# A change to a kernel

A Trainium2 kernel in Tile for eight cores. Each change is traced through the code before it is run; then its result is given, and at the end why.

## The inputs

From the reference program:

~~~python
kernel_name = 'mk_seq_preln_d1_jaxref_r4_55715e'
~~~

The reference program's inputs, by name, type and shape, before any split over the cores:

~~~text
L0_attn_x: bfloat16 [16, 512, 256]
L0_attn_ln0_w: bfloat16 [256]
L0_attn_ln0_b: bfloat16 [256]
L0_attn_ln1_w: bfloat16 [4, 256]
L0_attn_ln1_b: bfloat16 [4, 256]
L0_attn_ln2_w: bfloat16 [4, 256]
L0_attn_ln2_b: bfloat16 [4, 256]
L0_attn_time_decay: bfloat16 [4, 256]
L0_attn_time_first: bfloat16 [4, 256]
L0_attn_tmk: bfloat16 [4, 256]
L0_attn_tmv: bfloat16 [4, 256]
L0_attn_tmr: bfloat16 [4, 256]
L0_attn_Wk: bfloat16 [4, 256, 256]
L0_attn_Wv: bfloat16 [4, 256, 256]
L0_attn_Wr: bfloat16 [4, 256, 256]
L0_attn_Wo: bfloat16 [4, 256, 256]
L0_attn_cmk: bfloat16 [4, 256]
L0_attn_cmr: bfloat16 [4, 256]
L0_attn_Wck: bfloat16 [4, 1024, 256]
L0_attn_Wcv: bfloat16 [4, 256, 1024]
L0_attn_Wcr: bfloat16 [4, 256, 256]
L0_ffn_Wc: bfloat16 [256, 32, 4]
L0_ffn_bc: bfloat16 [32, 4]
L0_ffn_W1: bfloat16 [32, 4, 256, 32]
L0_ffn_b1: bfloat16 [32, 4, 32]
L0_ffn_W2: bfloat16 [32, 4, 256, 32]
L0_ffn_b2: bfloat16 [32, 4, 256]
~~~

## The kernel

This version passes the check below.

~~~python
from concourse import mybir
import concourse.bass as bass
F32 = mybir.dt.float32
BF = mybir.dt.bfloat16
F16 = mybir.dt.float16
A = mybir.AluOpType
AF = mybir.ActivationFunctionType
L, T, C, FF, NB = 4, 512, 256, 1024, 2
EPS = 1e-5
P0 = -12000.0
BIG = 1e30
LN16 = 2.772588722239781
RMIN = -36.0
def input_shard_spec():
    return {"L0_attn_x": (("core_a", "core_b", "hbm"), None, None)}
def kernel(tc, ins, outs):
    from contextlib import ExitStack
    with ExitStack() as st:
        _build(tc, ins, outs, st)
def _build(tc, ins, outs, st):
    nc = tc.nc
    v, g, s, pe = nc.vector, nc.gpsimd, nc.scalar, nc.tensor
    out = outs[0]
    ins = {k: a[tuple(slice(None) for _ in a.shape)] for k, a in ins.items()}
    out = out[:, :, :]
    X = {k[len("L0_attn_"):]: a for k, a in ins.items() if k.startswith("L0_attn_")}
    M = {k[len("L0_ffn_"):]: a for k, a in ins.items() if k.startswith("L0_ffn_")}
    cst = st.enter_context(tc.sbuf_pool(name="cst", bufs=1))
    wk = st.enter_context(tc.sbuf_pool(name="wk", bufs=2))
    psA = st.enter_context(tc.psum_pool(name="psA", bufs=4))
    psF = st.enter_context(tc.psum_pool(name="psF", bufs=4))
    def pa(dt=F32, name="pa"):
        return psA.tile([128, 512 if dt is F32 else 1024], dt, name=name, tag="pa")
    def pf(dt=F32, name="pf"):
        return psF.tile([128, 512 if dt is F32 else 1024], dt, name=name, tag="pf")
    s.preload_act_table_set("natural_log_exp_and_others")
    x0 = [cst.tile([128, 4, C], BF, name=f"x0_{b}") for b in range(NB)]
    lnw0 = cst.tile([128, C], BF, name="lnw0")
    lnb0 = cst.tile([128, C], BF, name="lnb0")
    PN = ["ln1_w", "ln1_b", "ln2_w", "ln2_b", "time_decay", "time_first", "tmk", "tmv", "tmr", "cmk", "cmr"]
    prow = cst.tile([44, C], BF, name="prow")
    WS = {"Wk": (256, 256), "Wv": (256, 256), "Wr": (256, 256), "Wo": (256, 256), "Wck": (1024, 256),
          "Wcr": (256, 256), "Wcv": (256, 1024)}
    MIXN = {"Wk": "tmk", "Wv": "tmv", "Wr": "tmr", "Wcr": "cmr"}
    W, FT = {}, {}
    def load_w(n, l):
        rows, cols = WS[n]
        t = wk.tile([128, cols // 128, rows], BF, name="w" + n, tag="raw" if n in MIXN else "w" + n,
                    bufs=4 if n in MIXN else 2)
        W[n, l] = t
        nc.sync.dma_start_transpose(out=t[:], in_=X[n][l])
    for b in range(NB):
        nc.sync.dma_start(out=x0[b][:], in_=X["x"][b].rearrange("(i p) c -> p i c", p=128))
        if b == 0:
            for i, n in enumerate(PN):
                nc.scalar.dma_start(out=prow[4 * i:4 * i + 4, :], in_=X[n])
            nc.scalar.dma_start(out=lnw0[:], in_=X["ln0_w"].partition_broadcast(128))
            nc.scalar.dma_start(out=lnb0[:], in_=X["ln0_b"].partition_broadcast(128))
            for n in ("Wk", "Wv", "Wr"):
                load_w(n, 0)
    for n in ("Wo", "Wcr", "Wck", "Wcv"):
        load_w(n, 0)
    def w_(n, l, kt, lo, hi):
        return W[n, l][:, kt, lo:hi]
    def fold(n, l, engs):
        ft_ = "fA" if n in ("Wk", "Wv") else "fB"
        if n in ("Wk", "Wr"):
            FT[ft_] = wk.tile([128, 2, 2, 2, 256], F16, name=ft_, tag=ft_, bufs=2)
        t = FT[ft_][:, 0 if n in ("Wk", "Wr") else 1]
        raw = W[n, l]
        k = 0
        for ab, pr_ in ((0, par), (1, par1m)):
            for ct in range(2):
                e = engs[k % len(engs)]
                k += 1
                sc = pr_(MIXN[n], l, ct)
                if e is s:
                    s.activation(t[:, ab, ct, :], raw[:, ct, :], AF.Copy, scale=sc)
                else:
                    e.tensor_scalar(t[:, ab, ct, :], raw[:, ct, :], sc, 0.0, A.mult, A.add)
        W[n, l] = t
    w1 = cst.tile([128, 2, 128, 32], BF, name="w1")
    w2t = cst.tile([128, 32, 256], BF, name="w2t")
    wc = cst.tile([128, 2, 128], BF, name="wc")
    b2n = cst.tile([128, 256], BF, name="b2n")
    b2p = cst.tile([128, 8, 32], BF, name="b2p")
    LB = cst.tile([3, 128], BF, name="LB")
    RT = cst.tile([3, 512], BF, name="RT")
    b1n = cst.tile([32, 128], BF, name="b1n")
    b1T = cst.tile([128, 32], F32, name="b1T")
    B1X = cst.tile([128, 32, 4, 16], BF, name="B1X")
    def moe_loads():
        for dh in range(2):
            nc.sync.dma_start(out=w1[:, dh], in_=M["W1"].rearrange("e s (p h) f -> h p (e s) f", h=2)[dh])
        nc.sync.dma_start(out=wc[:], in_=M["Wc"].rearrange("(h p) e s -> p h (e s)", p=128))
        nc.sync.dma_start(out=b2n[:], in_=M["b2"].rearrange("e s d -> (e s) d"))
        nc.sync.dma_start(out=b1n[:], in_=M["b1"].rearrange("e s f -> (e s f)").rearrange("(j q) -> j q", q=128))
        g.tensor_copy(b2p[:], b2n[:].rearrange("p (q k) -> p k q", k=8))
    def moe_w2(q):
        w2 = wk.tile([128, 8, 8, 32], BF, name="w2", tag="yi", bufs=1)
        for e4 in range(4):
            nc.sync.dma_start(out=w2[32 * e4:32 * e4 + 32],
                              in_=M["W2"][8 * q:8 * q + 8].rearrange("e s (p h) f -> s p e h f", h=8)[e4])
        v.transpose(w2t[:, q * 8:q * 8 + 8, :].rearrange("p a b -> p (a b)"), w2[:].rearrange("p a b c -> p (a b c)"))
    def moe_consts():
        tief = wk.tile([1, 512], F32, name="tief", tag="yi", bufs=1)
        tieh = wk.tile([1, 512], BF, name="tieh", tag="ga", bufs=2)
        tiel = wk.tile([1, 512], BF, name="tiel", tag="gb", bufs=2)
        g.memset(LB[:], 1.0)
        nc.sync.dma_start(out=LB[0:1], in_=M["bc"].rearrange("e s -> (e s)").unsqueeze(0))
        g.iota(tief[:].rearrange("p (a b) -> p a b", b=32), pattern=[[0, 16], [1, 32]], base=0, channel_multiplier=0,
               allow_small_or_imprecise_dtypes=True)
        g.tensor_scalar(tief[:], tief[:], 1e-6 / 31.0, 0.0, A.mult, A.add)
        g.tensor_copy(tieh[:], tief[:])
        g.tensor_tensor(tiel[:], tief[:], tieh[:], A.subtract)
        g.memset(RT[:], 1.0)
        nc.sync.dma_start(out=RT[1:2], in_=tieh[:])
        nc.sync.dma_start(out=RT[2:3], in_=tiel[:])
        b1p = pf(BF)
        pe.transpose(b1p[:, 0:32], b1n[:], idb[0:32, 0:32])
        v.tensor_copy(b1T[:], b1p[:, 0:32])
        gneg = cst.tile([128, 4], F32, name="gneg")
        g.tensor_scalar(gneg[:], gm[:], BIG, -BIG, A.mult, A.add)
        for e in range(4):
            bq = cst.tile([128, 32], F32, name="bq", tag=f"bq{e}")
            g.tensor_scalar(bq[:], b1T[:], gm[:, e:e + 1], gneg[:, e:e + 1], A.mult, A.add)
            g.tensor_copy(B1X[:, :, e, :], bq[:].unsqueeze(2).to_broadcast([128, 32, 16]))
    def ident(dt, val, name):
        t = cst.tile([128, 128], dt, name=name)
        g.memset(t[:], 0.0)
        g.affine_select(out=t[:], in_=t[:], compare_op=A.not_equal, fill=val, base=0, pattern=[[-1, 128]],
                        channel_multiplier=1)
        return t
    idb = ident(BF, 1.0, "idb")
    idp = ident(F16, 1.0, "idp")
    idn = ident(F16, -1.0, "idn")
    gm = cst.tile([128, 4], F32, name="gm")
    g.memset(gm[:], 1.0)
    g.affine_select(out=gm[:], in_=gm[:], compare_op=A.is_ge, fill=0.0, base=0, pattern=[[-32, 4]], channel_multiplier=1)
    g.affine_select(out=gm[:], in_=gm[:], compare_op=A.is_ge, fill=0.0, base=31, pattern=[[32, 4]], channel_multiplier=-1)
    ln16 = cst.tile([128, 1], F32, name="ln16")
    g.memset(ln16[:], LN16)
    one = cst.tile([128, 1], F32, name="one")
    g.memset(one[:], 1.0)
    epsc = cst.tile([128, 1], F32, name="epsc")
    g.memset(epsc[:], EPS)
    rmn = cst.tile([128, 1], F32, name="rmn")
    g.memset(rmn[:], -RMIN)
    pps = pf(BF)
    for ct in range(2):
        pe.transpose(pps[:, ct * 64:ct * 64 + 44], prow[:, ct * 128:ct * 128 + 128], idb[0:44, 0:44])
    prm = cst.tile([128, 2, 44], F32, name="prm")
    v.tensor_copy(prm[:], pps[:, 0:128].rearrange("p (a b) -> p a b", b=64)[:, :, 0:44])
    def par(n, l, ct):
        i = PN.index(n) * 4 + l
        return prm[:, ct, i:i + 1]
    prm2 = cst.tile([128, 2, 20], F32, name="prm2")
    v.tensor_scalar(prm2[:], prm[:, :, 24:44], -1.0, 1.0, A.mult, A.add)
    wdec = cst.tile([128, 2, 4], F32, name="wdec")
    s.activation(wdec[:], prm[:, :, 16:20], AF.Exp)
    v.tensor_scalar(wdec[:], wdec[:], -1.0, None, A.mult)
    def par1m(n, l, ct):
        i = (PN.index(n) - 6) * 4 + l
        return prm2[:, ct, i:i + 1]
    xr = [cst.tile([128, 4, C], F32, name=f"xr{b}") for b in range(NB)]
    hA = [cst.tile([128, 2, 513], F16, name=f"hA{b}") for b in range(NB)]
    hF = [cst.tile([128, 2, 513], F16, name=f"hF{b}") for b in range(NB)]
    ppT = [[cst.tile([128, 513], F16, name=f"pp{b}{o}") for o in range(2)] for b in range(NB)]
    aaT = [[cst.tile([128, 513], F16, name=f"aa{b}{o}") for o in range(2)] for b in range(NB)]
    bbT = [[cst.tile([128, 513], F16, name=f"bb{b}{o}") for o in range(2)] for b in range(NB)]
    for b in range(NB):
        g.memset(hA[b][:, :, 0:1], 0.0)
        g.memset(hF[b][:, :, 0:1], 0.0)
        for o in range(2):
            g.memset(ppT[b][o][:, 0:1], P0)
            g.memset(aaT[b][o][:, 0:1], 0.0)
            g.memset(bbT[b][o][:, 0:1], 0.0)
    def stats(src, b):
        st6 = wk.tile([128, 4, 6], F32, name="st6", tag=f"st6{b}")
        mv = wk.tile([128, 4, 2], F32, name="mv", tag=f"mv{b}")
        for i in range(4):
            v.bn_stats(st6[:, i, :], src[:, i, :])
            v.bn_aggr(mv[:, i, :], st6[:, i, :])
        rs = wk.tile([128, 4], F32, name="rs", tag=f"rs{b}")
        s.activation(rs[:], mv[:, :, 1], AF.Ln, bias=epsc[:])
        s.activation(rs[:], rs[:], AF.Exp, scale=-0.5)
        return mv, rs
    def norm16(src, b):
        mv, rs = stats(src, b)
        z = wk.tile([128, 4, C], F16, name="z", tag=f"z{b}", bufs=1)
        for i in range(4):
            v.tensor_scalar(z[:, i, :], src[:, i, :], mv[:, i, 0:1], rs[:, i:i + 1], A.subtract, A.mult)
        return z
    def to_cm(z, pool):
        pz = pool(F16)
        pzv = pz[:].rearrange("p (c t) -> p c t", c=2)
        for ct in range(2):
            for i in range(4):
                pe.transpose(pzv[:, ct, i * 128:(i + 1) * 128], z[:, i, ct * 128:(ct + 1) * 128], idp[:])
        return pzv
    def ln_cm(src, b, h, wn, bn, l, pool):
        z = norm16(src, b)
        pz = to_cm(z, pool)
        for ct in range(2):
            s.activation(h[:, ct, 1:513], pz[:, ct, :], AF.Identity, scale=par(wn, l, ct), bias=par(bn, l, ct))
    def mix(h, b, n, l, tag):
        xk = wk.tile([128, 2, T], F16, name="xk", tag=f"xk{tag}{b}", bufs=1)
        for ct in range(2):
            ga = wk.tile([128, T], F16, name="ga", tag="ga")
            gb = wk.tile([128, T], F16, name="gb", tag="gb")
            g.tensor_scalar(ga[:], h[:, ct, 0:512], par1m(n, l, ct), 0.0, A.mult, A.add)
            v.tensor_scalar(gb[:], h[:, ct, 1:513], par(n, l, ct), None, A.mult)
            v.tensor_tensor(xk[:, ct, :], ga[:], gb[:], A.add)
        return xk
    def init(b):
        mv, rs = stats(x0[b], b)
        t1 = wk.tile([128, 4], F32, name="t1i", tag=f"t1i{b}")
        t2 = wk.tile([128, 4], F32, name="t2i", tag=f"t2i{b}")
        cb = wk.tile([128, 4], F32, name="cbi", tag=f"cbi{b}")
        g.tensor_tensor(t1[:], rs[:], rs[:], A.mult)
        g.tensor_tensor(t1[:], t1[:], mv[:, :, 1], A.mult)
        s.activation(t1[:], t1[:], AF.Ln, bias=epsc[:])
        s.activation(t2[:], t1[:], AF.Exp, scale=-0.5)
        g.tensor_tensor(cb[:], t2[:], rs[:], A.mult)
        y = wk.tile([128, 4, C], F32, name="yi", tag="yi", bufs=1)
        for i in range(4):
            v.tensor_scalar(y[:, i, :], x0[b][:, i, :], mv[:, i, 0:1], cb[:, i:i + 1], A.subtract, A.mult)
        v.tensor_tensor(y[:], y[:], lnw0[:].unsqueeze(1).to_broadcast([128, 4, C]), A.mult)
        v.tensor_tensor(xr[b][:], y[:], lnb0[:].unsqueeze(1).to_broadcast([128, 4, C]), A.add)
    def attn(b, l):
        h = hA[b]
        ln_cm(xr[b], b, h, "ln1_w", "ln1_b", l, pa)
        yield
        rw = wk.tile([128, 2, T], F16, name="rw", tag=f"rw{b}", bufs=1)
        yield
        def proj(n, ot):
            p = pa()
            f = W[n, l]
            for ab in range(2):
                for ct in range(2):
                    pe.matmul(p[:], f[:, ab, ct, ot * 128:ot * 128 + 128], h[:, ct, 1 - ab:513 - ab],
                              start=(ab + ct == 0), stop=(ab + ct == 2))
            return p
        for ot in range(2):
            pp, aa, bb = ppT[b][ot], aaT[b][ot], bbT[b][ot]
            wd = wdec[:, ot, l:l + 1]
            kp = proj("Wk", ot)
            v.tensor_tensor_scan(pp[:, 1:513], wd.to_broadcast([128, 512]), kp[:], P0, A.add, A.max)
            yield
            pe.matmul(kp[:], idn[:], pp[:, 1:513], start=False, stop=True, skip_group_check=True)
            e2b = wk.tile([128, T], F16, name="e2b", tag=f"e2b{b}", bufs=2)
            s.activation(e2b[:], kp[:], AF.Exp)
            r1 = pa()
            pe.matmul(r1[:], idp[:], pp[:, 0:512], start=True, stop=False)
            pe.matmul(r1[:], idn[:], pp[:, 1:513], start=False, stop=True)
            e1b = wk.tile([128, T], F32, name="e1b", tag=f"e1b{b}", bufs=2)
            s.activation(e1b[:], r1[:], AF.Exp, bias=wd)
            vp = proj("Wv", ot)
            v16 = wk.tile([128, T], F16, name="v16", tag=f"v16{b}", bufs=2)
            s.activation(v16[:], vp[:], AF.Copy)
            yield
            v.tensor_tensor_scan(bb[:, 1:512], e1b[:, 0:511], e2b[:, 0:511], 0.0, A.mult, A.add)
            e2v = wk.tile([128, T], F16, name="e2v", tag=f"e2v{b}", bufs=2)
            v.tensor_tensor(e2v[:], e2b[:], v16[:], A.mult)
            pe.matmul(kp[:], idp[:], pp[:, 1:513], start=False, stop=False, skip_group_check=True)
            pe.matmul(kp[:], idn[:], pp[:, 0:512], start=False, stop=True, skip_group_check=True)
            y16 = wk.tile([128, T], F16, name="y16", tag=f"t1{b}", bufs=2)
            s.activation(y16[:], kp[:], AF.Relu, bias=par("time_first", l, ot))
            pe.matmul(kp[:], idn[:], y16[:], start=False, stop=True, skip_group_check=True)
            E1 = wk.tile([128, T], F16, name="E1", tag=f"E1{b}", bufs=2)
            E2 = wk.tile([128, T], F16, name="E2", tag=f"E2{b}", bufs=2)
            s.activation(E1[:], y16[:], AF.Exp, scale=-1.0)
            s.activation(E2[:], kp[:], AF.Exp, bias=par("time_first", l, ot))
            yield
            v.tensor_tensor_scan(aa[:, 1:512], e1b[:, 0:511], e2v[:, 0:511], 0.0, A.mult, A.add)
            rp = proj("Wr", ot)
            er = wk.tile([128, T], F32, name="er", tag=f"er{b}", bufs=2)
            s.activation(er[:], rp[:], AF.Relu, bias=rmn[:])
            s.activation(er[:], er[:], AF.Exp, scale=-1.0, bias=rmn[:])
            yield
            t3 = wk.tile([128, T], F16, name="t3", tag=f"e2b{b}", bufs=2)
            v.tensor_tensor(t3[:], E1[:], bb[:, 0:512], A.mult)
            dn = pa()
            pe.matmul(dn[:], idp[:], t3[:], start=True, stop=False)
            pe.matmul(dn[:], idp[:], E2[:], start=False, stop=True)
            zz = er
            v.scalar_tensor_tensor(zz[:], er[:], 1.0, dn[:], A.add, A.mult)
            s.activation(zz[:], zz[:], AF.Ln)
            gg = wk.tile([128, T], F16, name="gg", tag=f"t1{b}", bufs=2)
            s.activation(gg[:], zz[:], AF.Exp, scale=-1.0)
            yield
            t1 = E1
            t2 = wk.tile([128, T], F16, name="t2", tag=f"t2{b}", bufs=2)
            g.tensor_tensor(t2[:], E2[:], v16[:], A.mult)
            v.tensor_tensor(t1[:], E1[:], aa[:, 0:512], A.mult)
            v.tensor_tensor(t1[:], t1[:], t2[:], A.add)
            v.tensor_tensor(rw[:, ot, :], t1[:], gg[:], A.mult)
            yield
        for hh in range(2):
            po = pa()
            for ii in range(2):
                i = hh * 2 + ii
                for ot in range(2):
                    pe.matmul(po[:, ii * 256:ii * 256 + 256], rw[:, ot, i * 128:i * 128 + 128], w_("Wo", l, ot, 0, 256),
                              start=(ot == 0), stop=(ot == 1))
            xs = xr[b][:, 2 * hh:2 * hh + 2, :]
            v.tensor_tensor(xs, xs, po[:].rearrange("p (a c) -> p a c", a=2), A.add)
        yield
    def ffn(b, l, folds):
        h = hF[b]
        ln_cm(xr[b], b, h, "ln2_w", "ln2_b", l, pf)
        yield
        xk = mix(h, b, "cmk", l, "k")
        yield
        kf = wk.tile([128, 8, T], F16, name="kf", tag=f"kf{b}", bufs=1)
        for ft in range(8):
            p = pf()
            for ct in range(2):
                pe.matmul(p[:], w_("Wck", l, ct, ft * 128, ft * 128 + 128), xk[:, ct, :], start=(ct == 0), stop=(ct == 1))
            rl = wk.tile([128, T], F16, name="rl", tag="rl")
            s.activation(rl[:], p[:], AF.Relu, scale=0.25)
            (v if ft in (0, 3, 6) else g).tensor_tensor(kf[:, ft, :], rl[:], rl[:], A.mult)
            if ft % 2:
                if folds:
                    fold(("Wk", "Wv", "Wr", "Wcr")[ft // 2], l + 1, (g,))
                yield
        sg = wk.tile([128, 4, C], F16, name="sg", tag=f"rw{b}", bufs=1)
        for hh in range(2):
            p = pf()
            for ii in range(2):
                i = hh * 2 + ii
                f = W["Wcr", l]
                for ab in range(2):
                    for ct in range(2):
                        pe.matmul(p[:, ii * 256:ii * 256 + 256], h[:, ct, i * 128 + 1 - ab:i * 128 + 129 - ab],
                                  f[:, ab, ct, :], start=(ab + ct == 0), stop=(ab + ct == 2))
            er = wk.tile([128, T], F32, name="erf", tag=f"er{b}", bufs=2)
            s.activation(er[:], p[:], AF.Relu, bias=rmn[:])
            s.activation(er[:], er[:], AF.Exp, scale=-1.0, bias=rmn[:])
            s.activation(er[:], er[:], AF.Ln, bias=one[:])
            s.activation(sg[:, 2 * hh:2 * hh + 2, :].rearrange("p a c -> p (a c)"), er[:], AF.Exp, scale=-1.0, bias=ln16[:])
            yield
        for hh in range(2):
            p = pf()
            for ii in range(2):
                i = hh * 2 + ii
                for ft in range(8):
                    pe.matmul(p[:, ii * 256:ii * 256 + 256], kf[:, ft, i * 128:i * 128 + 128], w_("Wcv", l, ft, 0, 256),
                              start=(ft == 0), stop=(ft == 7))
            gt = wk.tile([128, 2, C], F32, name="gt", tag=f"e1b{b}", bufs=2)
            v.tensor_tensor(gt[:], sg[:, 2 * hh:2 * hh + 2, :], p[:].rearrange("p (a c) -> p a c", a=2), A.mult)
            xs = xr[b][:, 2 * hh:2 * hh + 2, :]
            g.tensor_tensor(xs, xs, gt[:], A.add)
            yield
    def moe(b):
        x1 = xr[b]
        v.tensor_tensor(x1[:], x1[:], x0[b][:], A.add)
        n16 = norm16(x1, b)
        pz = to_cm(n16, pa)
        nT = wk.tile([128, 2, T], F16, name="nT", tag=f"xkk{b}", bufs=1)
        s.activation(nT[:], pz, AF.Copy)
        yield
        lg = pa()
        for ct in range(2):
            pe.matmul(lg[:], wc[:, ct, :], nT[:, ct, :], start=(ct == 0), stop=False)
        pe.matmul(lg[:], LB[:], RT[:], start=False, stop=True)
        mx = wk.tile([128, 16], F32, name="mx", tag="mx")
        lgv = lg[:].rearrange("p (n t) -> p n t", t=32)
        v.tensor_reduce(mx[:], lgv, mybir.AxisListType.X, A.max)
        pT = wk.tile([128, 16, 32], F16, name="pT", tag=f"pT{b}", bufs=1)
        v.tensor_tensor(pT[:], lgv, mx[:].unsqueeze(2).to_broadcast([128, 16, 32]), A.is_equal)
        yield
        pq = pa(F16)
        for i in range(4):
            pe.transpose(pq[:, i * 128:i * 128 + 128], pT[:, 4 * i:4 * i + 4, :].rearrange("p a b -> p (a b)"), idp[:])
        bd = wk.tile([128, 4, 4, 128], F16, name="bd", tag="yi", bufs=1)
        for k in range(4):
            v.tensor_scalar(bd[:, :, k, :], pq[:, 0:512].rearrange("p (i e) -> p i e", i=4), gm[:, k:k + 1], None, A.mult)
        yield
        P16 = wk.tile([128, 2, 128, 16], F16, name="P16", tag=f"kf{b}", bufs=1)
        for i in range(4):
            for dh in range(2):
                p = pa()
                pe.matmul(p[:], n16[:, i, :].rearrange("p (m h) -> p h m", h=2)[:, dh, :],
                          bd[:, i].rearrange("p k e -> p (k e)"), start=True, stop=True)
                o = P16[:, dh, :, 4 * i:4 * i + 4].rearrange("p e k -> p k e")
                src = p[:].rearrange("p (k e) -> p k e", k=4)
                if dh:
                    s.activation(o, src, AF.Copy)
                else:
                    v.tensor_copy(o, src)
            yield
        inr = wk.tile([128, 32, 64], F16, name="inr", tag="yi", bufs=1)
        for jb in range(4):
            p = pa()
            pe.matmul(p[:], idb[:], B1X[:, jb * 8:jb * 8 + 8].rearrange("p j e n -> p (j e n)"), start=True, stop=False,
                      skip_group_check=True)
            for jj in range(8):
                j = jb * 8 + jj
                o = p[:, jj * 64:jj * 64 + 64]
                for dh in range(2):
                    pe.matmul(o, w1[:, dh, 4 * j:4 * j + 4, :].rearrange("p e f -> p (e f)"), P16[:, dh, 4 * j:4 * j + 4, :].rearrange("p e n -> p (e n)"),
                              start=False, stop=(dh == 1), skip_group_check=True)
            s.activation(inr[:, jb * 8:jb * 8 + 8, :].rearrange("p a b -> p (a b)"), p[:], AF.Relu)
            yield
        RT16 = [wk.tile([128, 128, 16], F16, name=f"RT16{dh}", tag=("fA", "fB")[dh], bufs=2) for dh in range(2)]
        for jb in range(4):
            for dh in range(2):
                p = pa()
                for jj in range(8):
                    j = jb * 8 + jj
                    pe.matmul(p[:, jj * 64:jj * 64 + 64], w2t[:, j, dh * 128:dh * 128 + 128], inr[:, j, :],
                              start=True, stop=True)
                o = RT16[dh][:, jb * 32:jb * 32 + 32, :].rearrange("p a b -> p (a b)")
                if dh:
                    s.activation(o, p[:], AF.Copy)
                else:
                    v.tensor_copy(o, p[:])
            yield
        R16 = wk.tile([128, 16, 256], F16, name="R16", tag=f"kf{b}", bufs=1)
        for q in range(4):
            p = pa(F16)
            for n in range(4):
                for dh in range(2):
                    pe.transpose(p[:, n * 256 + dh * 128:n * 256 + dh * 128 + 128], RT16[dh][:, :, q * 4 + n], idp[:])
            o = R16[:, q * 4:q * 4 + 4, :].rearrange("p a b -> p (a b)")
            if q % 2:
                s.activation(o, p[:], AF.Copy)
            else:
                v.tensor_copy(o, p[:])
            yield
        mine = wk.tile([128, 4, C], BF, name="mine", tag=f"xkk{b}", bufs=1)
        every = [wk.tile([128, 8, C], BF, name="every", tag="wWck" if i % 2 else "wWcv", bufs=2) for i in range(4)]
        with tc.collective(replica_groups=[list(range(8))], shared_outs=[e_[:] for e_ in every], sems=4) as cc:
            for i in range(4):
                p = pa()
                po = p[:, 0:256]
                pe.matmul(po, pT[:, 4 * i:4 * i + 4, :].rearrange("p a b -> p (a b)"),
                          b2p[:].rearrange("p a b -> p (a b)"), start=True, stop=True, skip_group_check=True)
                for n in range(4):
                    pe.matmul(p[32 * n:32 * n + 32, 0:256], pT[:, 4 * i + n, :], R16[:, 4 * i + n, :],
                              start=False, stop=True, skip_group_check=True, tile_position=(0, 32 * n))
                v.tensor_tensor(mine[:, i, :].rearrange("p (q k) -> p q k", k=8),
                                x1[:, i, :].rearrange("p (q k) -> p q k", k=8),
                                po.rearrange("p (k q) -> p q k", k=8), A.add)
                cc.remote_dma_broadcast_einops(every[i][:], mine[:, i, :], remote_sem=cc.sems[i],
                                               repeat="R p f -> S p R f")
            for i in range(4):
                cc.wait_inc(cc.sems[i], 16, acquire=[every[i][:]])
        for i in range(4):
            nc.sync.dma_start(out=out.rearrange("(r b) (i p) c -> b i p r c", b=2, p=128)[b, i], in_=every[i][:])
        yield
    def prog(b):
        init(b)
        yield
        for l in range(L):
            yield from attn(b, l)
            if b == 0 and l + 1 < L:
                for n in ("Wk", "Wv", "Wr", "Wcr"):
                    load_w(n, l + 1)
                for n in ("Wo", "Wck", "Wcv"):
                    load_w(n, l + 1)
            yield
            if b == 0 and l == 0:
                moe_loads()
            if b == 1 and l < 2:
                moe_w2(2 * l)
            yield from ffn(b, l, b == 0 and l + 1 < L)
            if b == 1 and l < 2:
                moe_w2(2 * l + 1)
            if b == 1 and l == 2:
                moe_consts()
        yield from moe(b)
    fold("Wk", 0, (v, g, s))
    fold("Wv", 0, (g, v, s))
    fold("Wr", 0, (g,))
    fold("Wcr", 0, (g,))
    pr = [prog(0), prog(1)]
    LAG = 12
    done = [False, False]
    step = 0
    while not all(done):
        for b in range(NB):
            if b == 1 and step < LAG:
                continue
            if not done[b]:
                try:
                    next(pr[b])
                except StopIteration:
                    done[b] = True
        step += 1
~~~

## The check

Each version is built for the chip and then run in the instruction-level simulator with its race detector on. The run must end, and the outputs must be finite and agree with the reference within bounds. A version can fail by a data race, a semaphore race, a deadlock, NaN or inf, wrong values, a read of memory that it has not written, or a refusal by the build. The simulator fills memory that was never written with NaN and refuses most reads of bytes that still belong to an earlier tile. Tile gives a tile its slot at its first write; tiles of one tag take their slots in the order in which the code first writes them, while other ready work may be reordered; a deadlock over slots is found when the kernel is built. The race detector takes semaphore waits and drains, with what follows from them, as order. Queue order serves between TensorE's matmuls and transposes, except in the row-tile case below; on another engine it does not order a compute instruction's write after an earlier compute instruction's read, whatever the distance. It also counts as data races, when nothing orders them, two engines on one PSUM bank and 32-partition quadrant, reads included; two matmuls from different row tiles of one tiling mode into one bank and quadrant; and two Pool instructions in which different Q7 cores both read or both write the same 16 partitions, the cores being counted from each operand's start partition. A wait on an engine's compute instruction covers its earlier compute instructions. Most reads of SBUF or PSUM bytes last written under another tensor's name are refused, padding included.

## Change 1, to the kernel above

~~~diff
--- before.py
+++ after.py
@@ -49,16 +49,15 @@
                     bufs=4 if n in MIXN else 2)
         W[n, l] = t
         nc.sync.dma_start_transpose(out=t[:], in_=X[n][l])
-    for b in range(NB):
-        nc.sync.dma_start(out=x0[b][:], in_=X["x"][b].rearrange("(i p) c -> p i c", p=128))
-        if b == 0:
-            for i, n in enumerate(PN):
-                nc.scalar.dma_start(out=prow[4 * i:4 * i + 4, :], in_=X[n])
-            nc.scalar.dma_start(out=lnw0[:], in_=X["ln0_w"].partition_broadcast(128))
-            nc.scalar.dma_start(out=lnb0[:], in_=X["ln0_b"].partition_broadcast(128))
-            for n in ("Wk", "Wv", "Wr"):
-                load_w(n, 0)
-    for n in ("Wo", "Wcr", "Wck", "Wcv"):
+    nc.sync.dma_start(out=x0[0][:], in_=X["x"][0].rearrange("(i p) c -> p i c", p=128))
+    nc.gpsimd.dma_start(out=lnw0[:], in_=X["ln0_w"].partition_broadcast(128))
+    nc.gpsimd.dma_start(out=lnb0[:], in_=X["ln0_b"].partition_broadcast(128))
+    for i, n in enumerate(PN):
+        (nc.scalar if i < 7 else nc.gpsimd).dma_start(out=prow[4 * i:4 * i + 4, :], in_=X[n])
+    for n in ("Wk", "Wv"):
+        load_w(n, 0)
+    nc.sync.dma_start(out=x0[1][:], in_=X["x"][1].rearrange("(i p) c -> p i c", p=128))
+    for n in ("Wr", "Wo", "Wcr", "Wck", "Wcv"):
         load_w(n, 0)
     def w_(n, l, kt, lo, hi):
         return W[n, l][:, kt, lo:hi]
@@ -175,27 +174,31 @@
             g.memset(ppT[b][o][:, 0:1], P0)
             g.memset(aaT[b][o][:, 0:1], 0.0)
             g.memset(bbT[b][o][:, 0:1], 0.0)
-    def stats(src, b):
-        st6 = wk.tile([128, 4, 6], F32, name="st6", tag=f"st6{b}")
-        mv = wk.tile([128, 4, 2], F32, name="mv", tag=f"mv{b}")
-        for i in range(4):
-            v.bn_stats(st6[:, i, :], src[:, i, :])
+    def rsqrt(o, var):
+        s.activation(o, var, AF.Ln, bias=epsc[:])
+        s.activation(o, o, AF.Exp, scale=-0.5)
+    def stats(src, b, hh):
+        st6 = wk.tile([128, 2, 6], F32, name="st6", tag=f"st6{b}{hh}")
+        mv = wk.tile([128, 2, 2], F32, name="mv", tag=f"mv{b}{hh}")
+        for i in range(2):
+            v.bn_stats(st6[:, i, :], src[:, 2 * hh + i, :])
             v.bn_aggr(mv[:, i, :], st6[:, i, :])
-        rs = wk.tile([128, 4], F32, name="rs", tag=f"rs{b}")
-        s.activation(rs[:], mv[:, :, 1], AF.Ln, bias=epsc[:])
-        s.activation(rs[:], rs[:], AF.Exp, scale=-0.5)
+        rs = wk.tile([128, 2], F32, name="rs", tag=f"rs{b}{hh}")
+        rsqrt(rs[:], mv[:, :, 1])
         return mv, rs
     def norm16(src, b):
-        mv, rs = stats(src, b)
         z = wk.tile([128, 4, C], F16, name="z", tag=f"z{b}", bufs=1)
-        for i in range(4):
-            v.tensor_scalar(z[:, i, :], src[:, i, :], mv[:, i, 0:1], rs[:, i:i + 1], A.subtract, A.mult)
+        for hh in range(2):
+            mv, rs = stats(src, b, hh)
+            for i in range(2):
+                v.tensor_scalar(z[:, 2 * hh + i, :], src[:, 2 * hh + i, :], mv[:, i, 0:1], rs[:, i:i + 1],
+                                A.subtract, A.mult)
         return z
     def to_cm(z, pool):
         pz = pool(F16)
         pzv = pz[:].rearrange("p (c t) -> p c t", c=2)
-        for ct in range(2):
-            for i in range(4):
+        for i in range(4):
+            for ct in range(2):
                 pe.transpose(pzv[:, ct, i * 128:(i + 1) * 128], z[:, i, ct * 128:(ct + 1) * 128], idp[:])
         return pzv
     def ln_cm(src, b, h, wn, bn, l, pool):
@@ -213,26 +216,26 @@
             v.tensor_tensor(xk[:, ct, :], ga[:], gb[:], A.add)
         return xk
     def init(b):
-        mv, rs = stats(x0[b], b)
-        t1 = wk.tile([128, 4], F32, name="t1i", tag=f"t1i{b}")
-        t2 = wk.tile([128, 4], F32, name="t2i", tag=f"t2i{b}")
-        cb = wk.tile([128, 4], F32, name="cbi", tag=f"cbi{b}")
-        g.tensor_tensor(t1[:], rs[:], rs[:], A.mult)
-        g.tensor_tensor(t1[:], t1[:], mv[:, :, 1], A.mult)
-        s.activation(t1[:], t1[:], AF.Ln, bias=epsc[:])
-        s.activation(t2[:], t1[:], AF.Exp, scale=-0.5)
-        g.tensor_tensor(cb[:], t2[:], rs[:], A.mult)
         y = wk.tile([128, 4, C], F32, name="yi", tag="yi", bufs=1)
-        for i in range(4):
-            v.tensor_scalar(y[:, i, :], x0[b][:, i, :], mv[:, i, 0:1], cb[:, i:i + 1], A.subtract, A.mult)
-        v.tensor_tensor(y[:], y[:], lnw0[:].unsqueeze(1).to_broadcast([128, 4, C]), A.mult)
-        v.tensor_tensor(xr[b][:], y[:], lnb0[:].unsqueeze(1).to_broadcast([128, 4, C]), A.add)
+        for hh in range(2):
+            mv, rs = stats(x0[b], b, hh)
+            t1 = wk.tile([128, 2], F32, name="t1i", tag=f"t1i{b}{hh}")
+            cb = wk.tile([128, 2], F32, name="cbi", tag=f"cbi{b}{hh}")
+            v.tensor_tensor(t1[:], rs[:], rs[:], A.mult)
+            v.tensor_tensor(t1[:], t1[:], mv[:, :, 1], A.mult)
+            rsqrt(t1[:], t1[:])
+            v.tensor_tensor(cb[:], t1[:], rs[:], A.mult)
+            for i in range(2 * hh, 2 * hh + 2):
+                v.tensor_scalar(y[:, i, :], x0[b][:, i, :], mv[:, i - 2 * hh, 0:1], cb[:, i - 2 * hh:i - 2 * hh + 1],
+                                A.subtract, A.mult)
+            h2 = slice(2 * hh, 2 * hh + 2)
+            v.tensor_tensor(y[:, h2], y[:, h2], lnw0[:].unsqueeze(1).to_broadcast([128, 2, C]), A.mult)
+            v.tensor_tensor(xr[b][:, h2], y[:, h2], lnb0[:].unsqueeze(1).to_broadcast([128, 2, C]), A.add)
     def attn(b, l):
         h = hA[b]
         ln_cm(xr[b], b, h, "ln1_w", "ln1_b", l, pa)
         yield
         rw = wk.tile([128, 2, T], F16, name="rw", tag=f"rw{b}", bufs=1)
-        yield
         def proj(n, ot):
             p = pa()
             f = W[n, l]
@@ -241,61 +244,71 @@
                     pe.matmul(p[:], f[:, ab, ct, ot * 128:ot * 128 + 128], h[:, ct, 1 - ab:513 - ab],
                               start=(ab + ct == 0), stop=(ab + ct == 2))
             return p
-        for ot in range(2):
-            pp, aa, bb = ppT[b][ot], aaT[b][ot], bbT[b][ot]
-            wd = wdec[:, ot, l:l + 1]
-            kp = proj("Wk", ot)
-            v.tensor_tensor_scan(pp[:, 1:513], wd.to_broadcast([128, 512]), kp[:], P0, A.add, A.max)
-            yield
-            pe.matmul(kp[:], idn[:], pp[:, 1:513], start=False, stop=True, skip_group_check=True)
-            e2b = wk.tile([128, T], F16, name="e2b", tag=f"e2b{b}", bufs=2)
-            s.activation(e2b[:], kp[:], AF.Exp)
+        def tl(name, dt=F16, tag=None):
+            return wk.tile([128, T], dt, name=f"{name}{b}", tag=f"{tag or name}{b}", bufs=2)
+        R2 = range(2)
+        wd = [wdec[:, ot, l:l + 1] for ot in R2]
+        uu = [par("time_first", l, ot) for ot in R2]
+        pp, aa, bb = ppT[b], aaT[b], bbT[b]
+        kp, e2b, e1b, v16, e2v, y16, E1, E2, er = ([None, None] for _ in range(9))
+        for ot in R2:
+            kp[ot] = proj("Wk", ot)
+            v.tensor_tensor_scan(pp[ot][:, 1:513], wd[ot].to_broadcast([128, 512]), kp[ot][:], P0, A.add, A.max)
+        yield
+        for ot in R2:
+            pe.matmul(kp[ot][:], idn[:], pp[ot][:, 1:513], start=False, stop=True, skip_group_check=True)
+            e2b[ot] = tl("e2b")
+            s.activation(e2b[ot][:], kp[ot][:], AF.Exp)
             r1 = pa()
-            pe.matmul(r1[:], idp[:], pp[:, 0:512], start=True, stop=False)
-            pe.matmul(r1[:], idn[:], pp[:, 1:513], start=False, stop=True)
-            e1b = wk.tile([128, T], F32, name="e1b", tag=f"e1b{b}", bufs=2)
-            s.activation(e1b[:], r1[:], AF.Exp, bias=wd)
+            pe.matmul(r1[:], idp[:], pp[ot][:, 0:512], start=True, stop=False)
+            pe.matmul(r1[:], idn[:], pp[ot][:, 1:513], start=False, stop=True)
+            e1b[ot] = tl("e1b", F32)
+            s.activation(e1b[ot][:], r1[:], AF.Exp, bias=wd[ot])
+            v.tensor_tensor_scan(bb[ot][:, 1:512], e1b[ot][:, 0:511], e2b[ot][:, 0:511], 0.0, A.mult, A.add)
+        yield
+        for ot in R2:
             vp = proj("Wv", ot)
-            v16 = wk.tile([128, T], F16, name="v16", tag=f"v16{b}", bufs=2)
-            s.activation(v16[:], vp[:], AF.Copy)
-            yield
-            v.tensor_tensor_scan(bb[:, 1:512], e1b[:, 0:511], e2b[:, 0:511], 0.0, A.mult, A.add)
-            e2v = wk.tile([128, T], F16, name="e2v", tag=f"e2v{b}", bufs=2)
-            v.tensor_tensor(e2v[:], e2b[:], v16[:], A.mult)
-            pe.matmul(kp[:], idp[:], pp[:, 1:513], start=False, stop=False, skip_group_check=True)
-            pe.matmul(kp[:], idn[:], pp[:, 0:512], start=False, stop=True, skip_group_check=True)
-            y16 = wk.tile([128, T], F16, name="y16", tag=f"t1{b}", bufs=2)
-            s.activation(y16[:], kp[:], AF.Relu, bias=par("time_first", l, ot))
-            pe.matmul(kp[:], idn[:], y16[:], start=False, stop=True, skip_group_check=True)
-            E1 = wk.tile([128, T], F16, name="E1", tag=f"E1{b}", bufs=2)
-            E2 = wk.tile([128, T], F16, name="E2", tag=f"E2{b}", bufs=2)
-            s.activation(E1[:], y16[:], AF.Exp, scale=-1.0)
-            s.activation(E2[:], kp[:], AF.Exp, bias=par("time_first", l, ot))
-            yield
-            v.tensor_tensor_scan(aa[:, 1:512], e1b[:, 0:511], e2v[:, 0:511], 0.0, A.mult, A.add)
+            v16[ot] = tl("v16")
+            s.activation(v16[ot][:], vp[:], AF.Copy)
+            e2v[ot] = tl("e2v")
+            v.tensor_tensor(e2v[ot][:], e2b[ot][:], v16[ot][:], A.mult)
+            v.tensor_tensor_scan(aa[ot][:, 1:512], e1b[ot][:, 0:511], e2v[ot][:, 0:511], 0.0, A.mult, A.add)
+        yield
+        for ot in R2:
+            pe.matmul(kp[ot][:], idp[:], pp[ot][:, 1:513], start=False, stop=False, skip_group_check=True)
+            pe.matmul(kp[ot][:], idn[:], pp[ot][:, 0:512], start=False, stop=True, skip_group_check=True)
+            y16[ot] = tl("y16", tag="t1")
+            s.activation(y16[ot][:], kp[ot][:], AF.Relu, bias=uu[ot])
+            pe.matmul(kp[ot][:], idn[:], y16[ot][:], start=False, stop=True, skip_group_check=True)
+            E1[ot] = tl("E1")
+            E2[ot] = tl("E2")
+            s.activation(E1[ot][:], y16[ot][:], AF.Exp, scale=-1.0)
+            s.activation(E2[ot][:], kp[ot][:], AF.Exp, bias=uu[ot])
+        yield
+        for ot in R2:
             rp = proj("Wr", ot)
-            er = wk.tile([128, T], F32, name="er", tag=f"er{b}", bufs=2)
-            s.activation(er[:], rp[:], AF.Relu, bias=rmn[:])
-            s.activation(er[:], er[:], AF.Exp, scale=-1.0, bias=rmn[:])
-            yield
-            t3 = wk.tile([128, T], F16, name="t3", tag=f"e2b{b}", bufs=2)
-            v.tensor_tensor(t3[:], E1[:], bb[:, 0:512], A.mult)
+            er[ot] = tl("er", F32)
+            s.activation(er[ot][:], rp[:], AF.Relu, bias=rmn[:])
+            s.activation(er[ot][:], er[ot][:], AF.Exp, scale=-1.0, bias=rmn[:])
+        yield
+        for ot in R2:
+            t3 = tl("t3", tag="e2b")
+            v.tensor_tensor(t3[:], E1[ot][:], bb[ot][:, 0:512], A.mult)
             dn = pa()
             pe.matmul(dn[:], idp[:], t3[:], start=True, stop=False)
-            pe.matmul(dn[:], idp[:], E2[:], start=False, stop=True)
-            zz = er
-            v.scalar_tensor_tensor(zz[:], er[:], 1.0, dn[:], A.add, A.mult)
+            pe.matmul(dn[:], idp[:], E2[ot][:], start=False, stop=True)
+            zz = er[ot]
+            v.scalar_tensor_tensor(zz[:], er[ot][:], 1.0, dn[:], A.add, A.mult)
             s.activation(zz[:], zz[:], AF.Ln)
-            gg = wk.tile([128, T], F16, name="gg", tag=f"t1{b}", bufs=2)
+            t2 = tl("t2")
+            g.tensor_tensor(t2[:], E2[ot][:], v16[ot][:], A.mult)
+            t1 = E1[ot]
+            v.tensor_tensor(t1[:], E1[ot][:], aa[ot][:, 0:512], A.mult)
+            v.tensor_tensor(t1[:], t1[:], t2[:], A.add)
+            gg = tl("gg", tag="t1")
             s.activation(gg[:], zz[:], AF.Exp, scale=-1.0)
-            yield
-            t1 = E1
-            t2 = wk.tile([128, T], F16, name="t2", tag=f"t2{b}", bufs=2)
-            g.tensor_tensor(t2[:], E2[:], v16[:], A.mult)
-            v.tensor_tensor(t1[:], E1[:], aa[:, 0:512], A.mult)
-            v.tensor_tensor(t1[:], t1[:], t2[:], A.add)
             v.tensor_tensor(rw[:, ot, :], t1[:], gg[:], A.mult)
-            yield
+        yield
         for hh in range(2):
             po = pa()
             for ii in range(2):
@@ -309,6 +322,10 @@
     def ffn(b, l, folds):
         h = hF[b]
         ln_cm(xr[b], b, h, "ln2_w", "ln2_b", l, pf)
+        if l == L - 1:
+            for hh in range(2):
+                h2 = slice(2 * hh, 2 * hh + 2)
+                g.tensor_tensor(xr[b][:, h2], xr[b][:, h2], x0[b][:, h2], A.add)
         yield
         xk = mix(h, b, "cmk", l, "k")
         yield
@@ -354,7 +371,6 @@
             yield
     def moe(b):
         x1 = xr[b]
-        v.tensor_tensor(x1[:], x1[:], x0[b][:], A.add)
         n16 = norm16(x1, b)
         pz = to_cm(n16, pa)
         nT = wk.tile([128, 2, T], F16, name="nT", tag=f"xkk{b}", bufs=1)
@@ -471,12 +487,8 @@
             if b == 1 and l == 2:
                 moe_consts()
         yield from moe(b)
-    fold("Wk", 0, (v, g, s))
-    fold("Wv", 0, (g, v, s))
-    fold("Wr", 0, (g,))
-    fold("Wcr", 0, (g,))
     pr = [prog(0), prog(1)]
-    LAG = 12
+    LAG = 8
     done = [False, False]
     step = 0
     while not all(done):
@@ -489,3 +501,8 @@
                 except StopIteration:
                     done[b] = True
         step += 1
+        if step == 1:
+            fold("Wk", 0, (v, g))
+            fold("Wv", 0, (g, v))
+            fold("Wr", 0, (g, v))
+            fold("Wcr", 0, (g,))
~~~

### Trace

1. The hunks in the diff's order.
- Loads: x0, ln0, parameter and weight DMAs are reordered over the sync, scalar and gpsimd queues; tiles `x0_*`, `lnw0`, `lnb0`, `prow`, `raw`.
- `stats`/`norm16`: halved, two blocks per call; tags `st6{b}{hh}`, `mv{b}{hh}`, `rs{b}{hh}`. `to_cm` swaps its loops.
- `init`: halved; `y` stays in tag `yi` (bufs=1); tags `t1i`, `cbi` gain `hh`.
- `attn`: both `ot` go phase by phase; `kp[0]` and `kp[1]` are held together in `pa` (4 banks); the number of yields changes.
- `ffn`: at `l == L - 1`, x0 is added to `xr` by Pool; `moe` loses that add.
- Driver: `LAG` goes from 12 to 8; the four folds run when `step == 1`, after init(0).

2. Loads. Does every moved tile still get its writer before its reader? `x0[0]`, `lnw0`, `lnb0`, the eleven `prow` slices (7 on scalar, 4 on gpsimd) and `x0[1]` are all written before `init`. The raw tag has bufs=4, and `Wk`, `Wv`, `Wr`, `Wcr` fill its four slots. All transposing DMAs stay on `nc.sync`, so there is one stream. Plain copies from gpsimd involve no cast. Closed.

3. Halved statistics. For hh=1, `src[:, 2 * hh + i, :]` covers rows 2 and 3, and `mv[:, i, 0:1]` with `rs[:, i:i + 1]` are indexed by i in 0..1. In `init`, `mv[:, i - 2 * hh, 0:1]` gives 0 and 1 for i = 2 and 3. `rsqrt(t1[:], t1[:])` is Ln in place of the input, then Exp in place, both elementwise on ScalarE; Tile orders the pair. The value rs * rsqrt(rs² * var + eps) is the earlier formula. `to_cm` writes the same eight blocks. These names are written before they are read.

4. Folds at `step == 1`. The increment stands before the test, so the block runs once, after b=0's first `next`, which is init. The first use is `proj("Wk", ot)` in b=0's call 2, so `W["Wk", 0]` already names the folded tile. Each `t[:, ab, ct, :]` is written for ab, ct in 0..1. Closed.

5. `attn` in PSUM. `kp[0]` and `kp[1]` live from phase 2 to the `E2` activation in phase 5. Meanwhile `r1` and `vp` take the other two banks and are released by one activation each. Would the other sequence hold two more kp? That depends on the step count. `attn` yields: ln, kp, r1, Wv, y16, Wr, t3, Wo, which is 8; `prog` yields once; `ffn` yields 1 + 1 + 4 + 2 + 2 = 10. A layer is 19 steps. With init at step 0, b=0's attn occupies steps 1 to 8, 20 to 27, and so on. b=1 begins at step 8, so its attn is 9 to 16, 28 to 35, and so on. The attns never overlap, so at most two kp are live.

6. `attn` tags. `e2b` holds e2b[0] and e2b[1]; t3 of ot=0 takes the slot of e2b[0], whose last reader is the `e2v` product, an earlier phase. `t1` does the same with y16 then gg, and y16 is last read by `E1` and the identity matmul. The `kp` matmuls keep start=False after the projection in the same order: k, k−pp', then +pp'−pp, then −y16. Each ot has its own bank, so no zero region is shared. The scans of bb and aa write 1:512, column 0 comes from the memsets, and readers take 0:512. Values hold.

7. The x0 add. The new `g.tensor_tensor(xr[b][:, h2], ..., x0[b][:, h2], A.add)` comes in code order after `ln_cm` has read xr, and before the ffn's `xs` add. Tile tracks both the write after read and the read after write. The sum is the same, and `norm16(x1, b)` follows both. Operands are SBUF only, which Pool may use.

8. `LAG` in `moe`. Does a shift of 8 instead of 12 collide with the shared tags? The `moe` tiles shared by both b are `yi` (bufs=1: `bd`, `inr`), `mx`, `fA`/`fB`, `wWck`/`wWcv` and the `pa` banks. Calls in `moe`, counted from 1: nT 1, pT 2, bd 3, P16 4–7, inr 8–11, RT16 12–15, R16 16–19, collective 20. b=0 makes its first moe call at step 1 + 4·19 = 77, and b=1 at 85.
- b=0: bd 79, P16 80–83, inr 84–87, RT16 88–91, R16 92–95, collective 96.
- b=1: nT 85, pT 86, bd 87, P16 88–91, inr 92–95.

9. Follow `yi`. b=0's `inr` takes the only slot at step 84. Its last readers are `pe.matmul(..., w2t[:, j, dh * 128:...], inr[:, j, :], ...)` with jb=3, at step 91. b=1's `bd` is coded at step 87 with tag `yi`, so its first write must wait until the matmuls of step 91 have run. That alone need not be a cycle, since other ready work can move ahead of it.

10. Now the `pa` order from step 87: b=0's last inr bank; b=1's `pq`; step 88: b=0's RT16 jb=0 banks for dh 0 and 1, then b=1's P16 i=0 banks for dh 0 and 1; step 89: b=0's RT16 jb=1 banks, and so on to jb=3 at step 91. Tiles of one tag are first written in code order. The first write of b=1's P16 i=0 bank is `pe.matmul(p[:], n16..., bd[:, i]...)`, which reads `bd`. So:
- RT16 jb=1 (step 89) may not take its bank before b=1's P16 i=0 (step 88) takes its own;
- that matmul needs `bd` of b=1;
- `bd` needs the `yi` slot, hence the release of b=0's `inr`;
- `inr` is released only after RT16 jb=1, 2 and 3.
The chain closes on itself. Can a free bank break it? No: the obstacle is the order of first writes inside `pa`, and more free banks would not reorder them.

11. Test the same count on the former code. Former attn yields: 2 + 12 + 1 = 15, so a layer was 26 steps, and b=0's moe began at step 105. RT16 ran at 116–119. With a lag of 12, b=1's moe began at 117 and its `bd` fell at 119, where b=0 is served first, so jb=3 of RT16 was already coded ahead of `bd`. Twelve is exactly the least lag that orders `bd` after the last reader of `inr`; 8 is four steps short. The count therefore agrees with the passing code.

12. Remaining places. `fA`/`fB` have two slots each, and the two RT16 pairs fit after the folded weights are done. `every` of b=1 waits for b=0's output DMAs, which depend on nothing of b=1. `mx` has two slots. The space change is small.

13. Weighing. Numerics, PSUM flags and the moved reads hold as traced. The slot cycle does not depend on a schedule: it follows from one `yi` slot, the code order of `pa` tiles and `LAG = 8`. The forecast is a deadlock over slots, found when the kernel is built, before any simulation.

Verdict before the run: it deadlocks (chance of passing: 4 in 100).

### Result

The version deadlocked.

~~~text
concourse.bass_interp.DeadlockException: Deadlock detected!
Tile bd_3258 (needed by I-3259, InstTensorScalarPtr from kernel.py::394) is waiting for a slot of tag 'yi' of pool 'wk' (bufs=1); all of that tag's slots are held by inr_3114.
If the tiles on a line above must be live at the same time, raise bufs= for their tag or give some of them another tag.
Core 0, ins I-3260, InstTensorScalarPtr from kernel.py::394 deadlocked waiting for instruction I-3259, InstTensorScalarPtr from kernel.py::394 to start in instruction I-3260
Core 0, ins I-3261, InstTensorScalarPtr from kernel.py::394 deadlocked waiting for instruction I-3260, InstTensorScalarPtr from kernel.py::394 to start in instruction I-3261
Core 0, ins I-3287, InstMatmult from kernel.py::400 deadlocked waiting for instruction I-3260, InstTensorScalarPtr from kernel.py::394 to complete in instruction I-3287
Core 0, ins I-3287, InstMatmult from kernel.py::400 deadlocked waiting for instruction I-3262, InstTensorScalarPtr from kernel.py::394 to complete in instruction I-3287
Core 0, ins I-3288, InstTensorCopy from kernel.py::407 deadlocked waiting for instruction I-3287, InstMatmult from kernel.py::400 to complete in instruction I-3288
Core 0, ins I-3290, InstMatmult from concourse/kerne
~~~

## Trying a fix

Steps 9 and 10 found this: `bd_3258` is batch 1's `bd`, waiting for the single `yi` slot that `inr_3114`, batch 0's `inr`, holds. The repair must separate these two live tiles; tag `fA` has two 4096-byte slots, so `LAG = 8` can stay.

~~~diff
--- before.py
+++ after.py
@@ -390,5 +390,5 @@
         for i in range(4):
             pe.transpose(pq[:, i * 128:i * 128 + 128], pT[:, 4 * i:4 * i + 4, :].rearrange("p a b -> p (a b)"), idp[:])
-        bd = wk.tile([128, 4, 4, 128], F16, name="bd", tag="yi", bufs=1)
+        bd = wk.tile([128, 4, 4, 128], F16, name="bd", tag="fA", bufs=2)
         for k in range(4):
             v.tensor_scalar(bd[:, :, k, :], pq[:, 0:512].rearrange("p (i e) -> p i e", i=4), gm[:, k:k + 1], None, A.mult)
~~~

In `fA` the order becomes bd 79, bd 87, RT16 88, RT16 96; the layer 3 weights are finished by then, and each reused slot has its last reader coded earlier, at 83 and 91. In `yi`, batch 1's `inr` at 92 follows the last read at 91. No space is added. The remaining risk is a fault hidden until now, such as a race or a routing tie turned by the moved x0 add. Chance of passing: 84 in 100.

The patched version passed the check.

The run confirms that the slot cycle is gone and no second fault shows, though not on a chip. The patch cures the fault, adds no space and keeps `LAG = 8`. "The repair must separate these two live tiles" is too strong: a lag of 12 would also place batch 1's `bd` at step 91, after batch 0's last `inr` reader. The patch gives up nothing of the change.

## Why change 1 failed

The deciding rule comes from the check: tiles of one tag are first written in code order. A wait for a slot is therefore safe when the slot's last readers, and the first writes in every tag that those readers need, are coded earlier.

Before the change, the 26-step layer with `LAG = 12` put batch 1's `bd` at step 119. Batch 0 is served first in a step, so its last RT16 block was already coded ahead.

On a chip. The build stops while the instructions are being ordered, so no program exists and nothing reaches a chip.

The trace in hindsight. Steps 8 to 10 decided it, and they hold: recounting gives the same 19-step layer, `bd` at 79 and 87, and RT16 at 88 to 91. Step 11's 26-step layer and its least lag of 12 also hold.

Step 4 is false in "The first use is `proj("Wk", ot)` in b=0's call 2" if calls are counted from 1, as in step 8: the second `next` ends at the yield after `ln_cm`, so `proj` runs in the third, at step 2. The folds still precede it.

Step 12 is false in saying that batch 0's output DMAs "depend on nothing of b=1": by the `pa` order of step 10, batch 0's later RT16 and collective banks come after banks that batch 1 writes first. No tile of batch 1 that waits for `every` is among those, so this adds no second cycle.

Step 7's "The sum is the same" holds only up to rounding, since x0 is now added before the ffn term.

The failing build settles the doubt left in step 9, whether other ready work could go ahead. It stopped before any numerics, PSUM flags or x0-add sum was tested. The patched version carries those hunks unchanged and stayed within the bounds, which tests them together and none alone.

To carry over. When a change alters the yields or the lag between interleaved generators, recount at which step each writes a tag that both share and whose slots can all be held. It is enough that the waiting first write is coded after the last reader of the slot. If it is coded before, check that nothing which that reader needs, its PSUM bank included, is ordered behind a tile that depends on the waiting write.
